# A change to a kernel

A Trainium2 kernel in Tile. Each change is traced through the code before it is run; then its result is given, and at the end why.

## The inputs

From the reference program:

~~~python
kernel_name = 'mk_prb_d2_jaxref_r4_730af6'
~~~

The reference program's inputs, by name, type and shape:

~~~text
L0_attn_x: float32 [1, 4096, 256]
L0_attn_W_q: float32 [256, 256]
L0_attn_W_k: float32 [256, 256]
L0_attn_W_v: float32 [256, 256]
L0_attn_W_g: float32 [256, 256]
L0_attn_W_o: float32 [256, 256]
L0_attn_log_decay: float32 [256]
L0_ffn_expert_sel: float32 [16, 256]
L0_ffn_keys: float32 [16, 256, 128]
L0_ffn_values: float32 [16, 128, 256]
L1_attn_Wg: float32 [4, 256, 256]
L1_attn_bg: float32 [4, 256]
L1_attn_Wv: float32 [4, 256, 256]
L1_attn_bv: float32 [4, 256]
L1_attn_Wd: float32 [4, 256, 256]
L1_attn_bd: float32 [4, 256]
L1_attn_gate_W: float32 [256, 4]
L1_ffn_gate_w: float32 [8, 256]
L1_ffn_gate_b: float32 [8]
L1_ffn_expert_bias: float32 [8]
L1_ffn_w1: float32 [8, 256, 1024]
L1_ffn_b1: float32 [8, 1024]
L1_ffn_w2: float32 [8, 1024, 256]
L1_ffn_b2: float32 [8, 256]
~~~

## The kernel

This version passes the check below. Parts that the changes do not touch are left out, as marked.

~~~python
from contextlib import ExitStack
from itertools import cycle, repeat
import numpy as np
import concourse.bass as bass
import concourse.tile as tile
from concourse import mybir
from concourse._compat import with_exitstack
from concourse.masks import make_identity, make_upper_triangular
F32 = mybir.dt.float32
I32 = mybir.dt.int32
AF = mybir.ActivationFunctionType
ALU = mybir.AluOpType
AX = mybir.AxisListType
P = 128
T, D = 4096, 256
DC = D // P
CHUNK = 32
TB = 512
NB = T // TB
HB = TB // 2
NT = TB // P
NTT = T // P
E0, H0 = 16, 128
EG = 4
SG = 2
QC = 32
SEVEN = 7
M = 4
E1, FF = 8, 1024
FC = FF // P
SL = 256
SN = SL // P
NF = (T - E1 * P) // SL
NU = (T + E1 * (P - 1)) // P - NF * SN
MU = T // P - NF * SN
NS = NF + NU
NC = T // SL
NG = M + E1
EPS = 1e-5
RG = T + P
PADS = E1 * RG
PE, SP, ACT, DVE, POOL = (getattr(mybir.EngineType, k) for k in ("PE", "SP", "Activation", "DVE", "Pool"))
@with_exitstack
def tile_two_layers(
    ctx: ExitStack,
    tc: tile.TileContext,
    x: bass.AP,
    w_qkgvo: bass.AP,
    log_decay: bass.AP,
    e_sel: bass.AP,
    e_keys: bass.AP,
# ... lines 52 to 59 left out
    w2: bass.AP,
    b2: bass.AP,
    out: bass.AP,
):
    nc = tc.nc
    const = ctx.enter_context(tc.tile_pool(name="const", bufs=1, side="left"))
    dram = ctx.enter_context(tc.tile_pool(name="dram", bufs=1, space=bass.MemoryType.DRAM))
    res = ctx.enter_context(tc.tile_pool(name="res", bufs=1, side="left"))
    small = ctx.enter_context(tc.tile_pool(name="small", bufs=2, side="left"))
    ident = const.tile([P, P], F32, name="ident")
    make_identity(nc, ident)
    before = const.tile([P, P], F32, name="before")
    make_upper_triangular(nc, before, val=1.0, diag=False)
    ones = const.tile([P, P], F32, name="ones")
    nc.gpsimd.memset(ones, 1.0)
    xs = {}
    def load_x(b):
        xs[b] = res.tile([P, NT, D], F32, name=f"x_{b}", tag="x", bufs=5)
        nc.sync.dma_start(out=xs[b], in_=x[b * TB : (b + 1) * TB, :].rearrange("(n p) d -> p n d", p=P))
    load_x(0)
    dec = const.tile([P, 1], F32, name="dec")
    nc.sync.dma_start(out=dec, in_=log_decay[0:1, 0:1].broadcast_to([P, 1]))
    nc.scalar.activation(dec, dec, AF.Sigmoid)
    step = const.tile([P, P], F32, name="step")
    nc.vector.tensor_scalar(step, ones, dec, None, ALU.mult)
    nc.vector.memset(step.rearrange("p (g c) -> p g c", c=CHUNK)[:, :, 0:1], 0.0)
    mask = const.tile([P, P], F32, name="mask")
    nc.vector.tensor_tensor_scan(mask, step, ident, 0.0, ALU.mult, ALU.add)
    last = res.tile([P, M, DC], F32, name="last")
    iota = const.tile([P, NC], I32, name="iota")
    nc.gpsimd.iota(iota, pattern=[[1, NC]], base=0, channel_multiplier=0)
    count = const.tile([P, NC], F32, name="count")
    nc.vector.tensor_copy(count, iota)
    rank = const.tile([P, E1], F32, name="rank")
    nc.vector.tensor_scalar(rank, count[:, :E1], -1.0, float(E1), ALU.mult, ALU.add)
    ids = const.tile([P, NTT], I32, name="ids")
    nc.gpsimd.iota(ids, pattern=[[P, NTT]], base=0, channel_multiplier=1)
    region = const.tile([P, E1], F32, name="region")
    nc.vector.tensor_scalar(region, count[:, :E1], float(RG), None, ALU.mult)
    run = const.tile([P, E1], F32, name="run")
    nc.vector.tensor_copy(run, region)
    keep = const.tile([P, E1, NT], F32, name="keep")
    nc.vector.memset(keep, 1.0)
    nc.vector.memset(keep[:, :, 0:1], 0.0)
    pad = const.tile([P, D + 1], F32, name="pad")
    nc.gpsimd.memset(pad, 0.0)
    nc.gpsimd.memset(pad[:, D : D + 1].bitcast(I32), T)
    sel_d = [dram.tile([E0, TB], F32, name=f"sel_d_{b}") for b in range(NB)]
    comb_d = [dram.tile([M, TB], F32, name=f"comb_d_{b}") for b in range(NB)]
    xs_d = dram.tile([PADS + SL, D + 1], F32, name="xs_d")
    base_d = dram.tile([T + 1, D], F32, name="base_d")
    def inverse_root(y, var):
        v = small.tile([P, NT], F32, name="v_eps")
        nc.vector.tensor_scalar(v, var, EPS, None, ALU.add)
        bits = small.tile([P, NT], I32, name="bits")
        nc.vector.tensor_scalar(bits, v.bitcast(I32), 1, None, ALU.logical_shift_right)
        nc.vector.tensor_scalar(y.bitcast(I32), bits, -1.0, float(0x5F3759DF), ALU.mult, ALU.add)
        s = small.tile([P, NT], F32, name="newton")
        for _ in range(4):
            nc.vector.scalar_tensor_tensor(s, y, -0.5, y, ALU.mult, ALU.mult)
            nc.vector.tensor_mul(s, s, v)
            nc.vector.scalar_tensor_tensor(y, s, 1.5, y, ALU.add, ALU.mult)
    def layernorm(xt, xn, mv, rstd):
        st = small.tile([P, NT, nc.vector.BN_STATS_DIM], F32, name="st")
        for n in range(NT):
            nc.vector.bn_stats(st[:, n, :], xt[:, n, :])
            nc.vector.bn_aggr(mv[:, n, :], st[:, n, :])
            if n == NT // 2 - 1:
                yield
        inverse_root(rstd, mv[:, :, 1])
        yield
        for n in range(NT):
            nc.vector.tensor_scalar(
                xn[:, n, :D], xt[:, n, :], mv[:, n, 0:1], rstd[:, n : n + 1], ALU.subtract, ALU.mult
            )
    def transposed(ps, banks, dst, src):
        for c in range(DC):
            pt = ps.tile([P, TB], F32, name="pt", tag=next(banks))
            for n in range(NT):
                nc.tensor.transpose(pt[:, n * P : (n + 1) * P], src[:, n, c * P : (c + 1) * P], ident)
            nc.scalar.copy(dst[:, c, :], pt)
            yield
    def first_max(wk, lg, nt, k, name):
        top = wk.tile([P, nt], F32, name=f"top_{name}")
        nc.vector.tensor_reduce(top, lg, AX.X, ALU.max)
        oh = wk.tile([P, nt, k], F32, name=f"oh_{name}")
        nc.vector.tensor_tensor(oh, lg, top.unsqueeze(2).broadcast_to([P, nt, k]), ALU.is_equal)
        nc.vector.tensor_tensor(oh, oh, rank[:, E1 - k :].unsqueeze(1).broadcast_to([P, nt, k]), ALU.mult)
        lead = wk.tile([P, nt], F32, name=f"lead_{name}")
        nc.vector.tensor_reduce(lead, oh, AX.X, ALU.max)
        nc.vector.tensor_tensor(oh, oh, lead.unsqueeze(2).broadcast_to([P, nt, k]), ALU.is_equal)
        return top, oh
    bs = const.tile([P, 3, M, DC], F32, name="bs")
    scan_only = ctx.enter_context(ExitStack())
    sums_only = ctx.enter_context(ExitStack())
    psc1 = ctx.enter_context(tc.tile_pool(name="ps_scan", bufs=1, space=bass.MemoryType.PSUM))
    xn1T = {}
    def blocks(pool, src, name, tag, eng, bufs=2):
        w = pool.tile([P, SG, SEVEN, P], F32, name=name, tag=tag, bufs=bufs)
        for k in range(2):
            for q in range(SG):
                eng.dma_start(out=w[:, q, 2 * k : 2 * k + 2, :], in_=src[k][:, q])
        return w
    def weight_sums(w, eng):
        a11, a12, a21, a22, s4, s2, s3 = (w[:, :, k, :] for k in range(SEVEN))
        eng.tensor_sub(s3, a11, a21)
        eng.tensor_add(a21, a21, a22)
        eng.tensor_sub(s2, a21, a11)
        eng.tensor_sub(s4, a12, s2)
    def column_sums(pool, xT, name, bufs):
        t = pool.tile([P, 4, HB], F32, name=name, tag="sums", bufs=bufs)
        b11, b12, b21, b22 = (xT[:, c, h * HB : (h + 1) * HB] for c in range(DC) for h in range(2))
        nc.gpsimd.tensor_sub(t[:, 0, :], b12, b11)
        nc.gpsimd.tensor_sub(t[:, 1, :], b22, t[:, 0, :])
        nc.gpsimd.tensor_sub(t[:, 2, :], b22, b12)
        nc.gpsimd.tensor_sub(t[:, 3, :], b21, t[:, 1, :])
        return b11, b21, b22, t[:, 3, :], t[:, 0, :], t[:, 1, :], t[:, 2, :]
    def seven(name, w, cols, z, bank, keep):
        def product(k, to, start):
            at = (0, 1, 4, 3, 2, 5, 6)[k - 1]
            for q in range(SG):
                nc.tensor.matmul(
                    to[:, q, :], w[:, q, at, :], cols[k - 1], start=start and q == 0, stop=True,
                    skip_group_check=True,
                )
        px, py = bank(f"px_{name}"), bank(f"py_{name}")
        product(1, px, True)
        product(2, py, True)
        u1 = keep(f"u1_{name}")
        nc.scalar.copy(u1, px)
        nc.vector.tensor_add(z[0][:, :, :HB], py, u1)
        yield
        product(6, px, False)
        pv = bank(f"pv_{name}")
        product(7, pv, True)
        u2 = keep(f"u2_{name}")
        nc.scalar.copy(u2, px)
        yield
        product(5, px, False)
# ... lines 199 to 207 left out
    PAIRS = [p for m in range(0, M, 2) for p in (((2, m), (2, m + 1)), ((0, m), (1, m)), ((0, m + 1), (1, m + 1)))]
    CHUNKS = 4
    UNITS = len(PAIRS) * CHUNKS
    wsum_d = [dram.tile([P, SG, SEVEN, P], F32, name=f"wsum_d_{s}") for s in range(len(PAIRS))]
    wraw_d = [dram.tile([P, SG, 4, P], F32, name=f"wraw_d_{s}") for s in range(len(PAIRS))]
    scan_w, cols1, pieces = {}, {}, []
    FIRST_PLAIN = (NB - 2) * len(PAIRS) + len(PAIRS) // 2
    def pair(s):
        (i, m), (j, n) = PAIRS[s]
        w = w_scan[:, i : j + 1, m] if m == n else w_scan[:, i, m : n + 1]
        return [w[:, :, :, ec * P : (ec + 1) * P] for ec in range(DC)]
    def scan_weights(i):
        if i in scan_w or i >= NB * len(PAIRS):
            return
        s = i % len(PAIRS)
        if i >= FIRST_PLAIN:
            scan_w[i] = sk.tile([P, SG, 4, P], F32, name=f"wr_{i}", tag="wset", bufs=2)
            nc.sync.dma_start(out=scan_w[i], in_=wraw_d[s])
        else:
            scan_w[i] = sk.tile([P, SG, SEVEN, P], F32, name=f"ws_{i}", tag="wset", bufs=2)
            nc.sync.dma_start(out=scan_w[i], in_=wsum_d[s])
    def scan_sums():
        with tc.tile_pool(name="stage", bufs=1, side="left") as stage:
            w = {}
            for s in range(len(PAIRS) + 2):
                if s < len(PAIRS):
                    w[s] = blocks(stage, pair(s), f"wst_{s}", f"wst_{s}", nc.sync, 1)
                if 0 <= s - 1 < len(PAIRS):
                    nc.sync.dma_start(out=wraw_d[s - 1], in_=w[s - 1][:, :, :4, :])
                if s >= 2:
                    weight_sums(w[s - 2], nc.gpsimd)
                    nc.gpsimd.dma_start(out=wsum_d[s - 2], in_=w[s - 2])
                yield
    def activate(z, src, s, ec, lo, hi):
        for q, (i, m) in enumerate(PAIRS[s]):
            nc.scalar.activation(
                z[ec][:, q, lo:hi], src[:, q, :], AF.Tanh if i == 1 else AF.Sigmoid, bias=bs[:, i, m, ec : ec + 1]
            )
    banks = cycle(("px", "py", "pv"))
    def bank_of(i, name):
        return name if i % 2 or name == "pv" else {"px": "py", "py": "px"}[name]
    def plain(i, z, b, s):
        w = scan_w[i]
        for ec in range(DC):
            for q, (k, m) in enumerate(PAIRS[s]):
                p = psc1.tile([P, TB], F32, name=f"p_{i}_{ec}_{q}", tag=next(banks))
# ... lines 254 to 261 left out
    def scans(b):
        acc = sk.tile([P, DC, TB], F32, name=f"acc1_{b}", tag="acc1", bufs=2)
        sums[b] = acc
        decays = None
        def decay(z, ec):
            nc.vector.tensor_scalar(z[ec], z[ec], 0.998, 0.001, ALU.mult, ALU.add)
        def gate(z, ec, alone):
            (nc.gpsimd if alone else nc.vector).tensor_mul(z[ec][:, 1, :], z[ec][:, 0, :], z[ec][:, 1, :])
        def scan(z, a, m, ec):
            h = z[ec][:, 1, :]
            state = last[:, m, ec : ec + 1]
            nc.vector.tensor_tensor_scan(h, a[ec][:, m % 2, :], h, 0.0 if b == 0 else state, ALU.mult, ALU.add)
            if b + 1 < NB:
                nc.gpsimd.tensor_copy(state, h[:, TB - 1 : TB])
        def weigh(z, m, ec):
            w, h = z[ec][:, 0, :], z[ec][:, 1, :]
            if m == 0:
                nc.vector.tensor_mul(acc[:, ec, :], h, cb[m])
            else:
                nc.vector.tensor_mul(w, h, cb[m])
                nc.vector.tensor_add(acc[:, ec, :], acc[:, ec, :], w)
# ... lines 283 to 297 left out
        for s in range(len(PAIRS)):
# ... lines 299 to 302 left out
            z = [
                sk.tile([P, SG, TB], F32, name=f"z_{i}_{ec}", tag="za" if is_decay else "zg", bufs=4)
                for ec in range(DC)
            ]
            if is_decay:
                for _, m in PAIRS[s]:
                    cb[m] = sk.tile([P, TB], F32, name=f"cb_{b}_{m}", tag="cb", bufs=4)
                    nc.sync.dma_start(out=cb[m], in_=comb_d[b][m : m + 1, :].broadcast_to([P, TB]))
            if i >= FIRST_PLAIN:
                for _ in plain(i, z, b, s):
# ... lines 313 to 316 left out
            else:
                it = seven(
                    f"s{i}", scan_w[i], cols1[b], z,
                    lambda n, i=i: psc1.tile([P, SG, HB], F32, name=n, tag=bank_of(i, n[:2])),
                    lambda n: su.tile([P, SG, HB], F32, name=n, tag="u", bufs=4),
# ... lines 322 to 331 left out
                px = next(it)
                activate(z, px, s, 0, HB, TB)
                next(it)
                rest_of(it)
                if s + 1 == len(PAIRS):
                    cols1.pop(b)
                def end(z=z, s=s):
                    activate(z, z[1], s, 1, 0, TB)
                    follow(z, s)
                late.append(end)
# ... lines 342 to 346 left out
    def room(name):
        return psc1.tile([P, 2, D], F32, name=name, tag=bank_of(steps_done // CHUNKS, "py"))
    def scans_out(b):
        acc = sums.pop(b)
        for k in range(NT // 2):
            if k:
                yield
            pt = room(f"pt1_{b}_{k}")
            for i in range(2):
                for ec in range(DC):
                    n = 2 * k + i
                    nc.tensor.transpose(
                        pt[:, i, ec * P : (ec + 1) * P], acc[:, ec, n * P : (n + 1) * P], ident
                    )
            nc.vector.tensor_add(xs[b][:, 2 * k : 2 * k + 2, :], xs[b][:, 2 * k : 2 * k + 2, :], pt)
        nc.gpsimd.dma_start(out=base_d[b * TB : (b + 1) * TB, :].rearrange("(n p) d -> p n d", p=P), in_=xs[b])
        yield 0
    def all_scans():
        for b in range(NB):
            yield from scans(b)
    HALF = (1, 2, 2, 1, 1, 2, 2, 1)
    SCANS_AT = [(0,) * E0, (0,) * len(HALF) + HALF] + [HALF + HALF] * (NB - 2)
    scan_steps = all_scans()
    steps_done = 0
    def scan_step(k=1):
        nonlocal steps_done
        for _ in range(k):
            if finished and steps_done % CHUNKS == 2 and next(finished[0], 0) == 0:
                finished.pop(0)
            n = 2 if len(pieces) > 4 else 1
            due = pieces[:n]
            del pieces[:n]
            next(scan_steps)
            steps_done += 1
            for piece in due:
                piece()
    def rest_of(it):
        for _ in it:
            pass
    filled, written = [], []
    def apart(dma, others, reason):
        for other in others:
            tc.declare_no_dep(dma.ins, other.ins, reason=reason)
        others.append(dma)
    ctx.enter_context(tc.manual_schedule(engines={PE, SP, ACT, DVE}))
    with ExitStack() as l0:
        wp = l0.enter_context(tc.tile_pool(name="w0", bufs=1, side="right"))
        wk = l0.enter_context(tc.tile_pool(name="work0", bufs=1, side="right"))
        ps = l0.enter_context(tc.tile_pool(name="ps0", bufs=1, space=bass.MemoryType.PSUM))
        pacc = l0.enter_context(tc.tile_pool(name="pacc", bufs=2, space=bass.MemoryType.PSUM))
        third = cycle(("b", "c", "a"))
        spare = repeat("c")
        es = wp.tile([P, DC, QC], F32, name="es")
        nc.gpsimd.memset(es, 0.0)
        nc.sync.dma_start(out=es[:, :, :E0], in_=e_sel)
        def load_w(i, pool, **kw):
            w = pool.tile([P, DC, D], F32, name=f"w5_{i}", **kw)
            nc.sync.dma_start(out=w, in_=w_qkgvo[i])
            return w
        wq, wkk = (load_w(i, wk, tag="selb", bufs=3) for i in (0, 1))
        wg, wv, wo = (load_w(i, wp) for i in (2, 3, 4))
        load_x(1)
        keys, vals, ksum_d = {}, {}, []
        def key_sums(i):
            g = i % (E0 // EG)
            if i in keys or i >= NB * (E0 // EG):
                return
            if i < E0 // EG:
                group = e_keys[:, g * EG : (g + 1) * EG].rearrange("p (q i) c h -> p q i c h", i=2)
                keys[i] = blocks(wp, [group[:, :, k] for k in range(2)], f"keys_{i}", "keys", nc.sync)
                ksum_d.append(dram.tile([P, SG, SEVEN, H0], F32, name=f"ksum_d_{g}"))
                if i > 1:
                    first_sums(i)
            else:
                keys[i] = wp.tile([P, SG, SEVEN, H0], F32, name=f"keys_{i}", tag="keys", bufs=2)
                nc.sync.dma_start(out=keys[i], in_=ksum_d[g])
        def first_sums(i):
            weight_sums(keys[i], nc.gpsimd if i else nc.vector)
            nc.gpsimd.dma_start(out=ksum_d[i], in_=keys[i])
        def values(i):
            g = i % (E0 // EG)
            if i in vals or i >= NB * (E0 // EG):
                return
            vals[i] = wp.tile([P, EG, D], F32, name=f"vals_{i}", tag="vals", bufs=2)
            nc.sync.dma_start(out=vals[i], in_=e_vals[:, g * EG : (g + 1) * EG])
        for i in range(2):
            key_sums(i)
            values(i)
        gate_w_sb = const.tile([P, DC, QC], F32, name="gate_w_sb")
        nc.gpsimd.memset(gate_w_sb, 0.0)
        nc.sync.dma_start(out=gate_w_sb[:, :, :NG], in_=w_gate)
        gbias = const.tile([P, 2, E1], F32, name="gbias")
        nc.sync.dma_start(out=gbias[:, 0, :], in_=gate_b.broadcast_to([P, E1]))
        nc.sync.dma_start(out=gbias[:, 1, :], in_=expert_bias.broadcast_to([P, E1]))
        def load_late():
            nc.gpsimd.dma_start(out=bs, in_=b_scan)
            for n in range(SN):
                nc.gpsimd.dma_start(out=xs_d[PADS + n * P : PADS + (n + 1) * P, :], in_=pad)
            nc.gpsimd.dma_start(out=base_d[T : T + 1, :], in_=pad[0:1, :D])
        wqk = wp.tile([P, DC, D], F32, name="wqk")
        def fold():
            raw = []
            for j, w in enumerate((wq, wkk)):
                r = wk.tile([P, DC, D], F32, name=f"raw_{j}", tag=f"proj{j}")
                pt = ps.tile([P, DC, D], F32, name=f"ptw_{j}", tag=next(third))
                for ec in range(DC):
                    for c in range(DC):
                        nc.tensor.transpose(
                            pt[:, ec, c * P : (c + 1) * P], w[:, c, ec * P : (ec + 1) * P], ident
                        )
                nc.vector.tensor_copy(r, pt)
                raw.append(r)
            pw = ps.tile([P, DC, D], F32, name="pw", tag=next(third))
            for c in range(DC):
                for ec in range(DC):
                    nc.tensor.matmul(
                        pw[:, c, :], raw[0][:, ec, c * P : (c + 1) * P], raw[1][:, ec, :],
                        start=(ec == 0), stop=(ec == DC - 1),
                    )
            nc.vector.tensor_copy(wqk, pw)
        def quarters(to, w, xT):
            for c in range(DC):
                for n in range(NT):
                    nc.tensor.matmul(
                        to[n * QC : (n + 1) * QC, :], w[:, c, :], xT[:, c, n * P : (n + 1) * P],
                        start=(c == 0), stop=(c == DC - 1), tile_position=(0, n * QC),
                    )
        def norm0(b, out):
            xn = wk.tile([P, NT, D], F32, name=f"xn_{b}", tag="xn")
            mv = small.tile([P, NT, 2], F32, name="mv")
            rstd = small.tile([P, NT], F32, name="rstd")
            yield from layernorm(xs[b], xn, mv, rstd)
            yield
            xnT = wk.tile([P, DC, TB], F32, name=f"xnT_{b}", tag="xnT", bufs=2)
            yield from transposed(ps, third if b == 0 else spare, xnT, xn)
            for n in range(NT):
                nc.gpsimd.tensor_add(xs[b][:, n, :], xs[b][:, n, :], xn[:, n, :])
            psel = ps.tile([P, P], F32, name=f"psel_{b}", tag=next(third if b == 0 else spare))
            quarters(psel, es, xnT)
            sel = wk.tile([P, P], F32, name=f"sel_{b}", tag="sel", bufs=1)
            nc.scalar.activation(sel, psel, AF.Sigmoid)
            for n in range(NT):
                nc.sync.dma_start(out=sel_d[b][:, n * P : (n + 1) * P], in_=sel[n * QC : n * QC + E0, :])
            out[b] = xnT
            yield
        def attention0(b, xnT):
            proj = []
            banks = cycle(("b", "c", "a"))
            for i, w in enumerate((wqk, wg)):
                t = wk.tile([P, DC, TB], F32, name=f"proj{i}_{b}", tag=f"proj{i}")
                for ec in range(DC):
                    pp = ps.tile([P, TB], F32, name=f"pp{i}_{b}_{ec}", tag=next(banks))
                    for c in range(DC):
                        nc.tensor.matmul(
                            pp, w[:, c, ec * P : (ec + 1) * P], xnT[:, c, :], start=(c == 0), stop=(c == DC - 1)
                        )
                    if i == 1:
                        nc.scalar.activation(t[:, ec, :], pp, AF.Sigmoid)
                    else:
                        nc.scalar.copy(t[:, ec, :], pp)
                proj.append(t)
            yT, gT = proj
            pst = ps.tile([P, NT, P], F32, name=f"pst_{b}", tag=next(banks))
            for n in range(NT):
                for c in range(DC):
                    nc.tensor.matmul(
                        pst[:, n, :], xnT[:, c, n * P : (n + 1) * P], yT[:, c, n * P : (n + 1) * P],
                        start=(c == 0), stop=(c == DC - 1),
                    )
            sT = wk.tile([P, NT, P], F32, name=f"sT_{b}", tag="sT")
            nc.vector.tensor_tensor(sT, pst, mask.unsqueeze(1).broadcast_to([P, NT, P]), ALU.mult)
            v = wk.tile([P, NT, D], F32, name=f"v_{b}", tag="proj0")
            for h in range(NT // 2):
                pv = ps.tile([P, 2, D], F32, name=f"pv_{b}_{h}", tag=next(banks))
                for k in range(2):
                    n = 2 * h + k
                    for c in range(DC):
                        nc.tensor.matmul(
                            pv[:, k, :], xnT[:, c, n * P : (n + 1) * P], wv[:, c, :],
                            start=(c == 0), stop=(c == DC - 1),
                        )
                nc.scalar.copy(v[:, 2 * h : 2 * h + 2, :], pv)
            yield
            for ec in range(DC):
                po = ps.tile([P, TB], F32, name=f"po_{b}_{ec}", tag="bc"[ec])
                for n in range(NT):
                    nc.tensor.matmul(
                        po[:, n * P : (n + 1) * P], v[:, n, ec * P : (ec + 1) * P], sT[:, n, :], start=True, stop=True
                    )
                nc.vector.tensor_tensor(gT[:, ec, :], po, gT[:, ec, :], ALU.mult)
            yield gT
        def selection(b, g):
            sb = []
            for i in range(2):
                t = wk.tile([P, SG, TB], F32, name=f"selb_{b}_{g}_{i}", tag="selb", bufs=3)
                nc.sync.dma_start(
                    out=t,
                    in_=sel_d[b][g * EG : (g + 1) * EG, :]
                    .rearrange("(q i) t -> i q t", i=2)[i].partition_broadcast(P),
                )
                sb.append(t)
            return sb
        NB_G = E0 // EG
        def experts0(b, cols, selb0, att, beside):
            acc = [pacc.tile([P, 2, D], F32, name=f"acc_{b}_{h}", tag="acc") for h in range(NT // 2)]
            rs = {}
            def scores(g):
                selb = selb0 if g == 0 else selection(b, g)
                r = [wk.tile([P, SG, TB], F32, name=f"rs_{b}_{g}_{i}", tag="rs", bufs=3) for i in range(2)]
                rs[g] = r
                def selected(i, src, lo, hi):
                    nc.vector.scalar_tensor_tensor(
                        r[i][:, :, lo:hi], src, 0.0, selb[i][:, :, lo:hi], ALU.max, ALU.mult
                    )
                it = seven(
                    f"{b}_{g}", keys.pop(NB_G * b + g), cols, r,
                    lambda n: ps.tile([P, SG, HB], F32, name=n, tag={"px": "a", "py": "c", "pv": "b"}[n[:2]]),
                    lambda n: wk.tile([P, SG, HB], F32, name=n, tag=n[:2]),
# ... lines 565 to 579 left out
            def into(n, lhsT, rhs, first, stop):
                nc.tensor.matmul(
                    acc[n // 2][:, n % 2, :], lhsT, rhs, start=first and n % 2 == 0, stop=stop, skip_group_check=True
                )
            def gated(n):
                for c in range(DC):
                    into(n, og[:, c, n * P : (n + 1) * P], wo[:, c, :], c == 0, False)
# ... lines 587 to 615 left out
        def norm1(b):
            xn = wk.tile([P, NT, D + 1], F32, name=f"xn1_{b}", tag="xn1")
            mv = small.tile([P, NT, 2], F32, name="mv")
            rstd = small.tile([P, NT], F32, name="rstd")
            rest_of(layernorm(xs[b], xn, mv, rstd))
            nc.gpsimd.tensor_copy(xn[:, :, D : D + 1].bitcast(I32), ids[:, b * NT : (b + 1) * NT].unsqueeze(2))
            yield
            xn1T[b] = sk.tile([P, DC, TB], F32, name=f"xn1T_{b}", tag="xn1T", bufs=2)
            side = spare if b + 1 < NB else third
            yield from transposed(ps, side, xn1T[b], xn)
            if b * len(PAIRS) < FIRST_PLAIN:
                cols1[b] = column_sums(su, xn1T[b], f"sums1_{b}", 2)
            pg = ps.tile([P, P], F32, name=f"pg_{b}", tag=next(side))
            quarters(pg, gate_w_sb, xn1T[b])
            gl = small.tile([P, P], F32, name="gl")
            nc.vector.tensor_copy(gl, pg)
            yield
            pl = ps.tile([P, NT, QC], F32, name=f"pl_{b}", tag=next(side))
            nc.tensor.transpose(pl.rearrange("p n e -> p (n e)"), gl, ident)
            lg = small.tile([P, NT, NG], F32, name="lg")
            nc.vector.tensor_copy(lg, pl[:, :, :NG])
            for k in range(2):
                nc.vector.tensor_tensor(
                    lg[:, :, M:], lg[:, :, M:], gbias[:, k, :].unsqueeze(1).broadcast_to([P, NT, E1]), ALU.add
                )
            v1, oh1 = first_max(small, lg[:, :, :M], NT, M, "m1")
            rest = small.tile([P, NT, M], F32, name="rest")
            nc.vector.scalar_tensor_tensor(rest, oh1, -3.0e38, lg[:, :, :M], ALU.mult, ALU.add)
            yield
            v2, oh2 = first_max(small, rest, NT, M, "m2")
            ex = small.tile([P, NT], F32, name="ex")
            nc.vector.tensor_sub(ex, v2, v1)
            yield
            den = small.tile([P, NT], F32, name="den")
            nc.scalar.activation(den, ex, AF.Sigmoid, scale=-1.0)
            nc.scalar.activation(ex, ex, AF.Sigmoid)
            comb = small.tile([P, M, NT], F32, name="comb")
            comb_v = comb.rearrange("p m n -> p n m")
            nc.vector.tensor_tensor(comb_v, oh1, den.unsqueeze(2).broadcast_to([P, NT, M]), ALU.mult)
            nc.vector.tensor_tensor(oh2, oh2, ex.unsqueeze(2).broadcast_to([P, NT, M]), ALU.mult)
            nc.vector.tensor_add(comb_v, comb_v, oh2)
            _, oh = first_max(small, lg[:, :, M:], NT, E1, "e")
            yield
            pct = ps.tile([P, P + 2 * NT * E1], F32, name=f"pct_{b}", tag=next(side))
            nc.tensor.transpose(pct[: M * NT, :P], comb.rearrange("p m n -> p (m n)"), ident)
            pr = pct[:, P:].rearrange("p (k n e) -> p k n e", k=2, n=NT)
            for k, w in enumerate((before, ones)):
                nc.tensor.matmul(
                    pr[:, k].rearrange("p n e -> p (n e)"), w, oh.rearrange("p n e -> p (n e)"), start=True, stop=True
                )
            combT = small.tile([M * NT, P], F32, name="combT")
            nc.vector.tensor_copy(combT, pct[: M * NT, :P])
            nc.sync.dma_start(out=comb_d[b].rearrange("m (n p) -> (m n) p", p=P), in_=combT)
            prs = small.tile([P, 2, NT, E1], F32, name="prs")
            nc.vector.tensor_copy(prs, pr)
            tot = prs[:, 1].rearrange("p n e -> p e n")
            upto = small.tile([P, E1, NT], F32, name="upto")
            nc.vector.tensor_copy(upto, tot)
            nc.vector.tensor_tensor_scan(
                upto.rearrange("p e n -> p (e n)"), keep.rearrange("p e n -> p (e n)"),
                upto.rearrange("p e n -> p (e n)"), 0.0, ALU.mult, ALU.add,
            )
            nc.vector.tensor_sub(tot, upto, tot)
            nc.vector.tensor_tensor(tot, tot, run.unsqueeze(2).broadcast_to([P, E1, NT]), ALU.add)
            row = small.tile([P, NT, E1], F32, name="row")
            nc.vector.tensor_add(row, prs[:, 0], prs[:, 1])
            nc.vector.tensor_mul(row, row, oh)
            pos = small.tile([P, NT], F32, name="pos")
            nc.vector.tensor_reduce(pos, row, AX.X, ALU.add)
            pos_i = small.tile([P, NT], I32, name="pos_i")
            nc.vector.tensor_copy(pos_i, pos)
            nc.vector.tensor_add(run, run, upto[:, :, NT - 1])
            for n in range(NT):
                to = nc.gpsimd.indirect_dma_start(
                    out=xs_d, out_offset=bass.IndirectOffsetOnAxis(ap=pos_i[:, n : n + 1], axis=0),
                    in_=xn[:, n, :], in_offset=None,
                )
                apart(to, filled, "tokens' rows differ")
            yield
        xnT = {}
        first = l0.enter_context(ExitStack())
        first.enter_context(tc.manual_schedule(engines={POOL}))
        rest_of(norm0(0, xnT))
        fold()
        for i in range(2):
            first_sums(i)
        for b in range(NB):
            cols = column_sums(wk, xnT[b], f"sums_{b}", 1)
            selb0 = selection(b, 0)
            if b > 0:
                back = norm1(b - 1)
                next(back)
            att = attention0(b, xnT[b])
            next(att)
            if b == 0:
                load_late()
            beside = {e: [] for e in range(E0)}
            if b + 2 < NB:
                beside[8].append(lambda b=b: load_x(b + 2))
            for e, k in enumerate(SCANS_AT[b]):
                if k:
                    beside[e].append(lambda k=k: scan_step(k))
            if b > 0:
                for e in (0, 1, 2, 3, 4, 5, 6):
                    beside[e].append(lambda: next(back))
            if b + 1 < NB:
                ahead = norm0(b + 1, xnT)
                for e in (5, 7, 8, 9, 10, 13):
                    beside[e].append(lambda: next(ahead))
# ... lines 725 to 731 left out
            if b == 0:
                first.close()
                rest_of(kept)
                sk = scan_only.enter_context(tc.tile_pool(name="scan", bufs=1, side="left"))
                su = sums_only.enter_context(tc.tile_pool(name="scan_sums", bufs=1, side="left"))
        l0_ps, between = ps, repeat("a")
        def room(name):
            return l0_ps.tile([P, 2, D], F32, name=name, tag=next(between))
        third = cycle("bc")
        back = norm1(NB - 1)
        next(back)
        scan_step(5)
        next(back)
        next(back)
        next(back)
        scan_step(1)
        next(back)
        scan_step(2)
        next(back)
        scan_step(1)
        next(back)
        scan_step(3)
        rest_of(back)
        scan_step(3)
    sums_only.close()
    table_only = ctx.enter_context(ExitStack())
    tb = table_only.enter_context(tc.tile_pool(name="table", bufs=1, side="left"))
    wk = ctx.enter_context(tc.tile_pool(name="work1", bufs=1, side="right"))
    ps = ctx.enter_context(tc.tile_pool(name="ps1", bufs=5, space=bass.MemoryType.PSUM))
    def room(name):
        return ps.tile([P, 2, D], F32, name=name, tag="ps")
    run_i = const.tile([P, E1], I32, name="run_i")
    nc.vector.tensor_copy(run_i, run)
    def fill():
        for e in range(E1):
            r = nc.sync.value_load(run_i[0:1, e : e + 1], min_val=e * RG, max_val=e * RG + T)
            to = nc.sync.dma_start(out=xs_d[bass.ds(r, P), :], in_=pad)
            apart(to, filled, "an expert's next rows are no token's")
            if e % 2:
                yield
    ends_filled = fill()
    cnt = tb.tile([P, E1], F32, name="cnt")
    nc.vector.tensor_sub(cnt, run, region)
    half = tb.tile([P, NC], F32, name="half")
    nc.vector.tensor_scalar(half, count[:, :NC], float(SL), float(P), ALU.mult, ALU.add)
    above = tb.tile([P, E1, NC], F32, name="above")
    nc.vector.tensor_tensor(
        above, cnt.unsqueeze(2).broadcast_to([P, E1, NC]), half.unsqueeze(1).broadcast_to([P, E1, NC]), ALU.is_gt
    )
    could = tb.tile([P, E1], F32, name="could")
    nc.vector.tensor_reduce(could, above, AX.X, ALU.add)
    ends = tb.tile([P, 2, E1], F32, name="ends")
    nc.vector.tensor_tensor_scan(ends[:, 0, :], ones[:, :E1], could, 0.0, ALU.mult, ALU.add)
    slots = tb.tile([P, 2, E1], F32, name="slots")
    nc.vector.tensor_sub(slots[:, 0, :], ends[:, 0, :], could)
    nc.vector.tensor_scalar(slots[:, 0, :], slots[:, 0, :], float(NF), None, ALU.min)
    nc.vector.tensor_scalar(ends[:, 0, :], ends[:, 0, :], float(NF), None, ALU.min)
    nc.vector.tensor_sub(slots[:, 0, :], ends[:, 0, :], slots[:, 0, :])
    nc.vector.scalar_tensor_tensor(slots[:, 1, :], could, float(SL), cnt, ALU.mult, ALU.is_lt)
    nc.vector.tensor_sub(could, could, slots[:, 0, :])
    nc.vector.scalar_tensor_tensor(slots[:, 1, :], could, float(SN), slots[:, 1, :], ALU.mult, ALU.add)
    nc.vector.tensor_tensor_scan(ends[:, 1, :], ones[:, :E1], slots[:, 1, :], 0.0, ALU.mult, ALU.add)
    next(ends_filled)
    scan_step(3)
    past = tb.tile([P, NS, E1], F32, name="past")
    for k, lo, n in ((0, 0, NF), (1, NF, NU)):
        nc.vector.tensor_tensor(
            past[:, lo : lo + n, :], ends[:, k, :].unsqueeze(1).broadcast_to([P, n, E1]),
            count[:, :n].unsqueeze(2).broadcast_to([P, n, E1]), ALU.is_le,
        )
    owner = tb.tile([P, NS], F32, name="owner")
    nc.vector.tensor_reduce(owner, past, AX.X, ALU.add)
    nc.vector.tensor_scalar(owner, owner, float(E1 - 1), None, ALU.min)
    owner_i = const.tile([P, NS], I32, name="owner_i")
    nc.vector.tensor_copy(owner_i, owner)
    next(ends_filled)
    scan_step(3)
    lead = tb.tile([P, 2, E1], F32, name="lead")
    nc.vector.tensor_sub(lead, slots, ends)
    nc.vector.scalar_tensor_tensor(lead[:, 0, :], lead[:, 0, :], float(SL), region, ALU.mult, ALU.add)
    nc.vector.scalar_tensor_tensor(lead[:, 1, :], lead[:, 1, :], float(P), region, ALU.mult, ALU.add)
    nc.vector.scalar_tensor_tensor(lead[:, 1, :], slots[:, 0, :], float(SL), lead[:, 1, :], ALU.mult, ALU.add)
    more = tb.tile([P, 2, E1 - 1], F32, name="more")
    nc.vector.tensor_sub(more, lead[:, :, 1:], lead[:, :, : E1 - 1])
    part = tb.tile([P, NS, E1 - 1], F32, name="part")
    for k, lo, n in ((0, 0, NF), (1, NF, NU)):
        nc.vector.tensor_tensor(
            part[:, lo : lo + n, :], past[:, lo : lo + n, : E1 - 1],
            more[:, k, :].unsqueeze(1).broadcast_to([P, n, E1 - 1]), ALU.mult,
        )
    at = tb.tile([P, NS], F32, name="at")
    nc.vector.tensor_reduce(at, part, AX.X, ALU.add)
    nc.vector.scalar_tensor_tensor(at[:, :NF], count[:, :NF], float(SL), at[:, :NF], ALU.mult, ALU.add)
    nc.vector.scalar_tensor_tensor(at[:, NF:], count[:, :NU], float(P), at[:, NF:], ALU.mult, ALU.add)
    nc.vector.tensor_tensor(at[:, NF:], at[:, NF:], lead[:, 1, 0:1].broadcast_to([P, NU]), ALU.add)
    none = tb.tile([P, NS], F32, name="none")
    nc.vector.tensor_scalar(none, at, -1.0, float(PADS), ALU.mult, ALU.add)
    nc.vector.tensor_mul(none, none, past[:, :, E1 - 1])
    nc.vector.tensor_add(at, at, none)
    at_i = const.tile([P, NS], I32, name="at_i")
    nc.vector.tensor_copy(at_i, at)
    used_i = const.tile([P, 1], I32, name="used_i")
    nc.vector.tensor_copy(used_i, ends[:, 1, E1 - 1 :])
    sets = {}
    def places(pool, **kinds):
        for name, (shape, n) in kinds.items():
            sets.setdefault(name, [])
            sets[name].append([pool.tile(shape, F32, name=f"{name}_{len(sets[name])}_{k}") for k in range(n)])
    def placed(name):
        return lambda j: sets[name][0][j % len(sets[name][0])] if j < NF else sets[name][1][j % len(sets[name][1])]
    w1p, w2p, b1p, b2p, xrp, xTp, brp = (placed(k) for k in ("w1p", "w2p", "b1p", "b2p", "xrp", "xTp", "brp"))
    places(
        wk, w1p=([P, DC, FF], 3), w2p=([P, FC, D], 3), b1p=([P, FC], 3), b2p=([P, D], 3),
        xrp=([P, SN, D + 1], 4), xTp=([P, DC, SL], 2), brp=([P, SN, D], 2),
    )
    places(wk, xrp=([P, 1, D + 1], 4), xTp=([P, DC, P], 2), brp=([P, 1, D], 2))
    def parts(j):
        return SN if j < NF else 1
    def weights(j):
        e = nc.sync.value_load(owner_i[0:1, j : j + 1], min_val=0, max_val=E1 - 1)
        nc.sync.dma_start(out=w1p(j), in_=w1[bass.ds(e, 1)].rearrange("o p c f -> p (o c) f"))
        nc.sync.dma_start(out=w2p(j), in_=w2[bass.ds(e, 1)].rearrange("o p c d -> p (o c) d"))
        nc.sync.dma_start(out=b1p(j), in_=b1[bass.ds(e, 1)].rearrange("o p c -> p (o c)"))
        nc.sync.dma_start(out=b2p(j), in_=b2[bass.ds(e, 1), :].broadcast_to([P, D]))
    def slot_rows(j):
        r = nc.sync.value_load(at_i[0:1, j : j + 1], min_val=0, max_val=PADS)
        nc.sync.dma_start(
            out=xrp(j)[:, : parts(j), :],
            in_=xs_d[bass.ds(r, parts(j) * P), :].rearrange("(n p) d -> p n d", p=P),
        )
    def token(j, n):
        return bass.IndirectOffsetOnAxis(ap=xrp(j)[:, n, D : D + 1].bitcast(I32), axis=0)
    def base_rows(j):
        for n in range(parts(j)):
            nc.gpsimd.indirect_dma_start(out=brp(j)[:, n, :], out_offset=None, in_=base_d, in_offset=token(j, n))
    def slot(j):
# ... lines 868 to 870 left out
        px = ps.tile([P, DC, sn * P], F32, name=f"px_{j}", tag="ps")
# ... lines 872 to 879 left out
        hT = wk.tile([P, FC, sn * P], F32, name=f"hT_{j}", tag="hT", bufs=2)
        for f in range(FC):
            ph = ps.tile([P, sn * P], F32, name=f"ph_{j}_{f}", tag="ps")
# ... lines 883 to 892 left out
        y = wk.tile([P, sn, D], F32, name=f"y_{j}", tag="y", bufs=3)
        for n in range(sn):
            py = ps.tile([P, D], F32, name=f"py_{j}_{n}", tag="ps")
# ... lines 896 to 924 left out
    for j in range(NS):
# ... lines 926 to 939 left out
        if j == 0:
            table_only.close()
            scan_only.close()
            tl = ctx.enter_context(tc.tile_pool(name="tails", bufs=1, side="left"))
# ... lines 944 to 955 left out
def _laid_out(inputs):
    a = {k: np.asarray(v) for k, v in inputs.items()}
    def rows(w):
        w = w.reshape(*w.shape[:-2], -1, P, w.shape[-1])
        return np.swapaxes(w, -3, -2)
# ... lines 961 to 980 left out
def kernel(**inputs):
# ... lines 982 to 985 left out
    for name, a in _laid_out(inputs).items():
        a = np.ascontiguousarray(a)
        arrays[f"in_{name}_dram"] = a
        args.append(
            nc.dram_tensor(f"in_{name}_dram", a.shape, mybir.dt.from_np(a.dtype), kind="ExternalInput").ap()
        )
    args.append(nc.dram_tensor("out_dram", (T, D), F32, kind="ExternalOutput").ap())
# ... lines 993 to 997 left out
~~~

## The check

Each version is built for the chip and then run in the instruction-level simulator with its race detector on. The run must end, and the outputs must be finite and agree with the reference within bounds. A version can fail by a data race, a semaphore race, a deadlock, NaN or inf, wrong values, a read of memory that it has not written, or a refusal by the build. The simulator fills memory that was never written with NaN and refuses most reads of bytes that still belong to an earlier tile. Tile gives a tile its slot at its first write; tiles of one tag take their slots in the order in which the code first writes them, while other ready work may be reordered; a deadlock over slots is found when the kernel is built.

## Change 1, to the kernel above

~~~diff
--- before.py
+++ after.py
@@ -66,6 +66,7 @@
     dram = ctx.enter_context(tc.tile_pool(name="dram", bufs=1, space=bass.MemoryType.DRAM))
     res = ctx.enter_context(tc.tile_pool(name="res", bufs=1, side="left"))
     small = ctx.enter_context(tc.tile_pool(name="small", bufs=2, side="left"))
+    ctx.enter_context(tc.manual_schedule(engines={PE, SP, ACT, DVE}))
     ident = const.tile([P, P], F32, name="ident")
     make_identity(nc, ident)
     before = const.tile([P, P], F32, name="before")
@@ -73,18 +74,20 @@
     ones = const.tile([P, P], F32, name="ones")
     nc.gpsimd.memset(ones, 1.0)
     xs = {}
-    def load_x(b):
+    def load_x(b, parts=1):
         xs[b] = res.tile([P, NT, D], F32, name=f"x_{b}", tag="x", bufs=5)
-        nc.sync.dma_start(out=xs[b], in_=x[b * TB : (b + 1) * TB, :].rearrange("(n p) d -> p n d", p=P))
-    load_x(0)
+        rows = x[b * TB : (b + 1) * TB, :].rearrange("(n p) d -> p n d", p=P)
+        for n in range(0, NT, NT // parts):
+            nc.sync.dma_start(out=xs[b][:, n : n + NT // parts, :], in_=rows[:, n : n + NT // parts, :])
+    load_x(0, NT)
     dec = const.tile([P, 1], F32, name="dec")
-    nc.sync.dma_start(out=dec, in_=log_decay[0:1, 0:1].broadcast_to([P, 1]))
-    nc.scalar.activation(dec, dec, AF.Sigmoid)
     step = const.tile([P, P], F32, name="step")
-    nc.vector.tensor_scalar(step, ones, dec, None, ALU.mult)
-    nc.vector.memset(step.rearrange("p (g c) -> p g c", c=CHUNK)[:, :, 0:1], 0.0)
     mask = const.tile([P, P], F32, name="mask")
-    nc.vector.tensor_tensor_scan(mask, step, ident, 0.0, ALU.mult, ALU.add)
+    def decay_mask():
+        nc.scalar.activation(dec, dec, AF.Sigmoid)
+        nc.vector.tensor_scalar(step, ones, dec, None, ALU.mult)
+        nc.vector.memset(step.rearrange("p (g c) -> p g c", c=CHUNK)[:, :, 0:1], 0.0)
+        nc.vector.tensor_tensor_scan(mask, step, ident, 0.0, ALU.mult, ALU.add)
     last = res.tile([P, M, DC], F32, name="last")
     iota = const.tile([P, NC], I32, name="iota")
     nc.gpsimd.iota(iota, pattern=[[1, NC]], base=0, channel_multiplier=0)
@@ -115,7 +118,7 @@
         nc.vector.tensor_scalar(bits, v.bitcast(I32), 1, None, ALU.logical_shift_right)
         nc.vector.tensor_scalar(y.bitcast(I32), bits, -1.0, float(0x5F3759DF), ALU.mult, ALU.add)
         s = small.tile([P, NT], F32, name="newton")
-        for _ in range(4):
+        for _ in range(3):
             nc.vector.scalar_tensor_tensor(s, y, -0.5, y, ALU.mult, ALU.mult)
             nc.vector.tensor_mul(s, s, v)
             nc.vector.scalar_tensor_tensor(y, s, 1.5, y, ALU.add, ALU.mult)
@@ -388,7 +391,6 @@
         for other in others:
             tc.declare_no_dep(dma.ins, other.ins, reason=reason)
         others.append(dma)
-    ctx.enter_context(tc.manual_schedule(engines={PE, SP, ACT, DVE}))
     with ExitStack() as l0:
         wp = l0.enter_context(tc.tile_pool(name="w0", bufs=1, side="right"))
         wk = l0.enter_context(tc.tile_pool(name="work0", bufs=1, side="right"))
@@ -396,15 +398,16 @@
         pacc = l0.enter_context(tc.tile_pool(name="pacc", bufs=2, space=bass.MemoryType.PSUM))
         third = cycle(("b", "c", "a"))
         spare = repeat("c")
+        def load_w(i, pool, eng, **kw):
+            w = pool.tile([P, DC, D], F32, name=f"w5_{i}", **kw)
+            eng.dma_start(out=w, in_=w_qkgvo[i])
+            return w
+        wq, wkk = (load_w(i, wk, nc.scalar, tag="selb", bufs=3) for i in (0, 1))
+        nc.scalar.dma_start(out=dec, in_=log_decay[0:1, 0:1].broadcast_to([P, 1]))
         es = wp.tile([P, DC, QC], F32, name="es")
         nc.gpsimd.memset(es, 0.0)
         nc.sync.dma_start(out=es[:, :, :E0], in_=e_sel)
-        def load_w(i, pool, **kw):
-            w = pool.tile([P, DC, D], F32, name=f"w5_{i}", **kw)
-            nc.sync.dma_start(out=w, in_=w_qkgvo[i])
-            return w
-        wq, wkk = (load_w(i, wk, tag="selb", bufs=3) for i in (0, 1))
-        wg, wv, wo = (load_w(i, wp) for i in (2, 3, 4))
+        wg, wv, wo = (load_w(i, wp, nc.sync) for i in (2, 3, 4))
         load_x(1)
         keys, vals, ksum_d = {}, {}, []
         def key_sums(i):
@@ -454,7 +457,7 @@
                         nc.tensor.transpose(
                             pt[:, ec, c * P : (c + 1) * P], w[:, c, ec * P : (ec + 1) * P], ident
                         )
-                nc.vector.tensor_copy(r, pt)
+                nc.scalar.copy(r, pt)
                 raw.append(r)
             pw = ps.tile([P, DC, D], F32, name="pw", tag=next(third))
             for c in range(DC):
@@ -463,7 +466,7 @@
                         pw[:, c, :], raw[0][:, ec, c * P : (c + 1) * P], raw[1][:, ec, :],
                         start=(ec == 0), stop=(ec == DC - 1),
                     )
-            nc.vector.tensor_copy(wqk, pw)
+            nc.scalar.copy(wqk, pw)
         def quarters(to, w, xT):
             for c in range(DC):
                 for n in range(NT):
@@ -471,23 +474,36 @@
                         to[n * QC : (n + 1) * QC, :], w[:, c, :], xT[:, c, n * P : (n + 1) * P],
                         start=(c == 0), stop=(c == DC - 1), tile_position=(0, n * QC),
                     )
-        def norm0(b, out):
-            xn = wk.tile([P, NT, D], F32, name=f"xn_{b}", tag="xn")
-            mv = small.tile([P, NT, 2], F32, name="mv")
-            rstd = small.tile([P, NT], F32, name="rstd")
-            yield from layernorm(xs[b], xn, mv, rstd)
-            yield
-            xnT = wk.tile([P, DC, TB], F32, name=f"xnT_{b}", tag="xnT", bufs=2)
-            yield from transposed(ps, third if b == 0 else spare, xnT, xn)
+        def residual(b, xn):
             for n in range(NT):
                 nc.gpsimd.tensor_add(xs[b][:, n, :], xs[b][:, n, :], xn[:, n, :])
-            psel = ps.tile([P, P], F32, name=f"psel_{b}", tag=next(third if b == 0 else spare))
+        def chosen(b, xnT, bank):
+            psel = ps.tile([P, P], F32, name=f"psel_{b}", tag=bank)
             quarters(psel, es, xnT)
             sel = wk.tile([P, P], F32, name=f"sel_{b}", tag="sel", bufs=1)
             nc.scalar.activation(sel, psel, AF.Sigmoid)
             for n in range(NT):
                 nc.sync.dma_start(out=sel_d[b][:, n * P : (n + 1) * P], in_=sel[n * QC : n * QC + E0, :])
-            out[b] = xnT
+        def norm0(b, out):
+            xn = wk.tile([P, NT, D], F32, name=f"xn_{b}", tag="xn")
+            mv = small.tile([P, NT, 2], F32, name="mv")
+            rstd = small.tile([P, NT], F32, name="rstd")
+            out[b] = xnT = wk.tile([P, DC, TB], F32, name=f"xnT_{b}", tag="xnT", bufs=2)
+            yield from layernorm(xs[b], xn, mv, rstd)
+            yield
+            if b == 0:
+                fold()
+                decay_mask()
+                pt = [ps.tile([P, TB], F32, name=f"pt_{c}", tag=next(third)) for c in range(DC)]
+                for n in range(NT):
+                    for c in range(DC):
+                        nc.tensor.transpose(pt[c][:, n * P : (n + 1) * P], xn[:, n, c * P : (c + 1) * P], ident)
+                nc.scalar.copy(xnT[:, 0, :], pt[0])
+                nc.vector.tensor_copy(xnT[:, 1, :], pt[1])
+            else:
+                yield from transposed(ps, spare, xnT, xn)
+            residual(b, xn)
+            chosen(b, xnT, next(third if b == 0 else spare))
             yield
         def attention0(b, xnT):
             proj = []
@@ -696,7 +712,6 @@
         first = l0.enter_context(ExitStack())
         first.enter_context(tc.manual_schedule(engines={POOL}))
         rest_of(norm0(0, xnT))
-        fold()
         for i in range(2):
             first_sums(i)
         for b in range(NB):
@@ -740,19 +755,19 @@
         third = cycle("bc")
         back = norm1(NB - 1)
         next(back)
-        scan_step(5)
+        scan_step(4)
         next(back)
         next(back)
         next(back)
-        scan_step(1)
+        scan_step(2)
         next(back)
         scan_step(2)
         next(back)
         scan_step(1)
         next(back)
-        scan_step(3)
+        scan_step(4)
         rest_of(back)
-        scan_step(3)
+        scan_step(2)
     sums_only.close()
     table_only = ctx.enter_context(ExitStack())
     tb = table_only.enter_context(tc.tile_pool(name="table", bufs=1, side="left"))
~~~

### Trace

1. The diff, in order.
   - `manual_schedule` for PE, SP, ACT and DVE opens before `ident`, not before `l0`.
   - `load_x` gains `parts`. Block 0 arrives in four DMAs into `xs[0]`.
   - The `dec` load moves to the ACT queue. Its sigmoid, `step` and `mask` move into `decay_mask()`.
   - Newton goes from 4 rounds to 3.
   - `wq` and `wkk` (tag `selb`, bufs 3) load on ACT, before `es`.
   - `fold` evacuates PSUM with `nc.scalar.copy`, and is called inside `norm0(0)`.
   - `norm0` is split into `residual` and `chosen`. Block 0 gets interleaved transposes into two banks.
   - The tail `scan_step` counts go from 5,1,2,1,3,3 to 4,2,2,1,4,2.

2. `load_x`. With `parts=4` and NT=4, n is 0, 1, 2, 3, each slice `[P,1,256]`. With `parts=1`, `range(0,4,4)` gives n=0 and the whole tile. The four DMAs together write everything `bn_stats` reads, and Tile tracks each write.

3. `dec` and `mask`. Does any reader of `mask` come before its write? The only printed reader is `sT` in `attention0`, called after `rest_of(norm0(0, xnT))`, which runs `decay_mask()`. On ACT the `dec` DMA precedes the sigmoid, and Tile supplies the completion wait. `step` reads `ones`, and `mask` reads `ident`; both are written at the top. Closed.

4. Newton. The seed error is near 3.4 %. With e -> 1.5e^2 it becomes about 1.7e-3, then 4.5e-6, then below fp32 rounding. The fp32 ALU rounds the integer subtraction to tens of ulps, far below the seed error. Three rounds reach rounding level, so this gives no wrong values.

5. Banks of block 0. `third` cycles b, c, a.
   - Old: `pt` b, c; `psel` a; `ptw_0` b; `ptw_1` c; `pw` a.
   - New: `ptw_0` b; `ptw_1` c; `pw` a; `pt_0` b; `pt_1` c; `psel` a.
   - Six draws both times, so the phase afterwards is unchanged.

   Can PE and ACT block each other? PE order is `ptw_0`, `ptw_1`, `pw`, then the xn transposes. ACT order is copy r0, copy r1, copy `wqk`, sigmoid `dec`, copy `pt[0]`. Each PE group needs only earlier ACT copies, so no cycle forms. ScalarE may read PSUM and write SBUF. `pt[0]` and `pt[1]` are in different banks, so the ACT and DVE reads do not meet in one bank.

6. Tag `selb`, bufs 3. `wq` and `wkk` take two slots. The first `selb_0_0` tile takes the third, and the next takes a slot freed by fold's transposes, issued earlier on PE. SP waits on nothing later. `raw_0` and `raw_1` use `proj0` and `proj1` and are last read by the `pw` matmuls, before `attention0` writes those tags. Closed.

7. `norm0` yields. For b>0: two from `layernorm`, one, two from `transposed`, one last, which is 6. The `ahead` list (5,7,8,9,10,13) also has 6. `out[b]` is set earlier, but its printed readers come in the next outer trip. The tile takes its slot at its first write, so the early `tile()` call changes nothing. Closed.

8. Earlier manual scheduling. DVE waits on Pool's `iota`, and SP's `es` waits on Pool's memset; Pool is not yet in manual order and needs nothing from them that comes later. What `make_identity` issues is not printed; nothing printed forms a cycle.

9. Tail counts. Both sums are 15, but the position relative to `back` matters. What does each call trace? Count `norm1` yields:
   - Y1 after the `ids` copy.
   - Y2 and Y3 in `transposed`.
   - Y4 after `gl`.
   - Y5 after `rest`.
   - Y6 after `ex`.
   - Y7 after `first_max(..., "e")`.
   - Then `pct`, `combT` and the DMA into `comb_d[b]`, then Y8.

   The tail calls `next(back)` 1+3+1+1+1 = 7 times and stops at Y7. The write of `comb_d[7]` is therefore traced in `rest_of(back)`.

10. Scan steps before the tail. HALF sums to 12. `SCANS_AT` gives 0, 12, then six times 24, which is 156. A block has `UNITS` = 6 x 4 = 24 steps. Check on a first trip: in b=1 `back` gets its 8th next at e=6, writing `comb_d[0]`, and scans(0) starts at e=8. Middle trip b=4: steps at e=0..7 end block 2, `comb_d[3]` is written at e=6, and block 3 starts at e=8. The 24 count agrees with both. After the loop, 156 = 6 x 24 + 12, halfway through block 6.

11. The tail in the old version: before `rest_of(back)`, 5+1+2+1+3 = 12, reaching 168 = 7 x 24. Block 6 just ends, and block 7 starts after the `comb_d[7]` write. The new version: 4+2+2+1+4 = 13, reaching 169. The 13th step enters `scans(7)` before `rest_of(back)`.

12. What does step 169 trace? For s=0, `PAIRS[0]` is `((2,0),(2,1))`. The gates use 0 and tanh 1, so index 2 is the decay and `is_decay` holds. The printed lines allocate `z`, then for m=0 and 1 issue `nc.sync.dma_start(out=cb[m], in_=comb_d[b][m : m + 1, :]...)`, then enter `plain` (i=42, `FIRST_PLAIN`=39). Lines 283 to 302 and the yields of `plain` are partly left out. A first yield ahead of the `cb` loads would avoid this, but the exact 12 of the old tail fits loads in a block's first step.

13. Does a dependency repair it? Tile builds read-after-write edges from writes already traced. `comb_d[7]` is a fresh DRAM tile whose only printed write comes later, so the later write could at most be made to wait for the read. SP is also in manual order, with the `cb` load ahead of the `comb_d[7]` store. The load reads DRAM that nobody wrote, on every schedule.

14. The other moves of steps: 4 then 2 before Y5, still within block 6, whose `comb_d[6]` and `xn1T[6]` were written in the loop. `xn1T[7]` is written by Y3, before step 169, so only the combine weights are missing.

15. Weighing. The start-up changes close. The certain fault on the printed lines is the read of `comb_d[7]` ahead of its first write, met as an unwritten-memory read before any NaN could reach an output. A refusal by the build over the unwritten tile, or NaN found downstream, are the lesser alternatives. The unseen yields leave some doubt. The forecast is a read of never-written memory.

Verdict before the run: it reads memory that it has not written, or goes out of bounds (chance of passing: 12 in 100).

### Result

The version produced NaN or inf.

~~~text
NonfiniteError: comb_d_7_122 has 65536 nan elements, 100%
~~~

## Trying a fix

Step 11 found it, with steps 12 and 13: `comb_d_7` is block 7's weights, and 65536 is one `cb` broadcast, P x TB = 128 x 512, all unwritten. The repair must leave 12 steps before `rest_of(back)`; returning one past it keeps the total 15.

~~~diff
--- before.py
+++ after.py
@@ -766,7 +766,7 @@
         scan_step(1)
         next(back)
-        scan_step(4)
+        scan_step(3)
         rest_of(back)
-        scan_step(2)
+        scan_step(3)
     sums_only.close()
     table_only = ctx.enter_context(ExitStack())
~~~

The tail becomes 4, 2, 2, 1, 3, 3: 12 steps reach 168 = 7 x 24, so block 7 starts after the store into `comb_d[7]`, and the load gets its read-after-write edge. The total of 15 stays, as does the move of one step from the first call to the second, which remains in block 6. The remaining risk is a second fault in the new start-up order or in three Newton rounds, hidden by the NaN; the trace closed these. Chance of passing: 90 in 100.

The patched version passed the check.

The pass confirms that the start-up changes and three Newton rounds hold in the check; no chip ran it. The patch cures the fault, giving up only the fourth step before `rest_of(back)`. "The repair must leave 12 steps" is too strong: for this fault any count up to 12 would do, so an earlier call could have given the step up. The order inside a block's first step rests on left-out lines.

## Why change 1 failed

The deciding rule comes from the program order of the calls: Tile orders a read only after writes already traced, so it adds no wait for a store that the code issues later. Before the change, 156 + 12 = 168 = 7 × 24 protected these lines, since block 7 could not start until `rest_of(back)` had issued the store.

A chip would be harmed too: the load would take whatever that DRAM held as the combine weights. Not run.

The trace in hindsight. Steps 9 to 11 decided it and hold: before `rest_of(back)` the tail makes 7 `next(back)` calls, and 13 scan steps where it had made 12. Step 15 is right that `comb_d[7]` is read before its first write, but its forecast of the form of failure is false: the result is NaN or inf, not a refused read of unwritten memory. Its lesser alternative, NaN "found downstream", does not fit either: the message names `comb_d_7` itself, the memory that the load reads.

Step 12 rested on left-out lines for where a block's first yield falls. The two results bear its reading out: the `cb` loads come in the step that opens block 7. The patched version keeps the start-up changes and the three Newton rounds, and its pass agrees with what steps 3 to 8 concluded.

To carry over. When step counts are moved between two interleaved generators, recount the running total at each point where one generator writes what the other reads; an equal overall sum (15 here) does not by itself keep the order.
